# A change to a kernel

A Trainium2 kernel in raw Bass. Each change is traced through the code before it is run; then its result is given, and at the end why.

## The kernel

This version passes the check below. Parts that the changes do not touch are left out, as marked.

~~~python
from contextlib import ExitStack
import math
import concourse.bass as bass
import concourse.mybir as mybir
import numpy as np
F32 = mybir.dt.float32
BF16 = mybir.dt.bfloat16
F16 = mybir.dt.float16
I32 = mybir.dt.int32
ALU = mybir.AluOpType
ACT = mybir.ActivationFunctionType
AX = mybir.AxisListType
P = 128
D = 128
J = 7
U = 4
SCORE, SHARE = 2, 1
EAHEAD = 5
JN = 7
# ... lines 20 to 40 left out
def wait(eng, sem, value, passed=None):
    if isinstance(value, int) and value <= 0:
        return
    eng.wait_ge(sem, value)
    if passed is not None and not isinstance(value, int):
        eng.sem_inc(passed, 1)
class Chain:
    def __init__(self, eng, sem, per=0):
        self.eng, self.sem, self.per, self.base, self.n = eng, sem, per, 0, 0
# ... lines 50 to 57 left out
class Span:
    def __init__(self, blocks):
        self.TN, self.NB = blocks, blocks * UB
PIECES = 32
class Net:
    def __init__(self, nc, args, outs):
# ... lines 64 to 68 left out
        self.NB = self.COLS // J
        self.T = self.NB // U
# ... lines 71 to 75 left out
    def semaphore(self, what):
# ... lines 77 to 86 left out
def rows(table, j=JN):
    n = table.shape[0] // P * P
    return table[0:n].rearrange("(p b j) d -> p b (j d)", p=P, j=j)
def wide(col, n):
    return col.to_broadcast([P, n])
class Chunk:
    def __init__(self, k, t, u, lag=0):
        self.t, self.u = t, u + lag
        self.n = t * UB + self.u
        self.there = not isinstance(t, int) or 0 <= self.n < k.NB
    def slot(self, ring):
        return self.u % ring
    def count(self, per, more):
        return self.n * per + more
# ... lines 101 to 104 left out
class Steps:
    def __init__(self, eng, sem, passed, shared=False):
        self.passed = passed
        self.eng, self.sem, self.shared, self.per, self.chunk, self.n = eng, sem, shared, None, None, 0
# ... lines 109 to 113 left out
    def put(self, *steps):
        steps[-1].then_inc(self.sem, 1)
        self.n += 1
    def land(self):
        wait(self.eng, self.sem, self.chunk.count(self.per, self.n) if self.shared and self.per is not None else self.n)
    def __call__(self, *independent):
        self.put(*independent)
        self.land()
    def before_form_without_wait(self, passed):
        if self.shared and not isinstance(self.chunk.t, int):
# ... lines 124 to 127 left out
class Order:
    def __init__(self, eng, sems, passed):
        self.eng, self.sems, self.passed = eng, sems, passed
        self.count, self.now = [0] * len(sems), 0
# ... lines 132 to 137 left out
        self.count[self.now] = 0
    def put(self, ins):
        ins.then_inc(self.sems[self.now], 1)
        self.count[self.now] += 1
        return self.now, self.count[self.now]
    def land(self, mark):
        self.eng.wait_ge(self.sems[mark[0]], mark[1])
# ... lines 145 to 163 left out
class Places:
    def __init__(self, k, sb, name):
        self.k = k
        COLS, BITS = k.COLS, k.BITS
        self.moves = sb(f"{name}_moves", [P, BITS, COLS], I32)
        self.bits = sb(f"{name}_bits", [P, BITS], I32)
        self.count = sb(f"{name}_count", [P, 1])
        self.row, self.at = sb(f"{name}_row", [P, 1]), sb(f"{name}_at", [P, 1])
# ... lines 172 to 175 left out
    def together(self, dve, step, picked, value, w):
        k = self.k
        COLS = k.COLS
# ... lines 179 to 207 left out
    def place(self, dve, step, base, w):
        COLS = float(self.k.COLS)
# ... lines 210 to 245 left out
def setup(k):
    nc, A = k.nc, k.a
    NB, COLS, T = k.NB, k.COLS, k.T
    early = k.early
    with ExitStack() as c:
        sb = lambda n, s, d=F32: c.enter_context(nc.sbuf_tensor(k.name(n), s, d))
        ps = lambda n: c.enter_context(nc.psum_tensor(k.name(n), [P, 512], F32))
        sem = lambda n: k.semaphore(n)
# ... lines 254 to 257 left out
        a0, a1, count, before = cols("a0"), cols("a1"), cols("count"), cols("before")
# ... lines 259 to 261 left out
        rec = sb("rec", [P, NB, FIELDS, J], I32)
# ... lines 263 to 289 left out
        flat = lambda ap: ap.rearrange("(p c) -> p c", p=P)
# ... lines 291 to 295 left out
        with nc.Block() as b:
            @b.sync
            def _(sp):
                sp.dma_start(dst_i[:], flat(A["dst"][1 : 1 + n_ext])).then_inc(loaded, 16)
                sp.dma_start(nxt_i[:], flat(A["dst"][2 : 2 + n_ext])).then_inc(loaded, 16)
                sp.dma_start(prv_i[:], flat(A["dst"][0:n_ext])).then_inc(loaded, 16)
                sp.dma_start(src_i[:], flat(A["src"])).then_inc(loaded, 16)
                sp.dma_start(w_in[:], A["weight"].rearrange("(p c) o -> p (c o)", p=P)).then_inc(loaded, 16)
                src = A["src"].rearrange("(p b j) -> p b j", p=P, j=J)
                def one(t, u):
                    if isinstance(t, int) and t == 0 and u == UB - 1:
                        with nc.allow_non_contiguous_dma(reason="columns of gains"):
                            for tile, ap in k.raw.loads:
                                sp.dma_start(tile, ap).then_inc(raw_in, 16)
                    ch = Chunk(early, t, u, EAHEAD)
# ... lines 311 to 314 left out
                    if ch.there:
                        wait(sp, got_in[ch.slot(UB)], (ch.use(UB) + 1) * 16 * J)
                        sp.dma_start(rows(k.xsrc)[:, ch.n, :], got[:, ch.slot(UB)].rearrange("p j d -> p (j d)")).then_inc(put_out[ch.slot(UB)], 16)
                walk(early, sp, one, EAHEAD, 0)
# ... lines 319 to 362 left out
            def _(dve):
# ... lines 364 to 459 left out
                dve.wait_ge(counted, NB)
# ... lines 461 to 537 left out
            def _(pe):
# ... lines 539 to 550 left out
                def body(t):
                    for u in range(U):
                        blk = t * U + u
                        chunk(blk, u, isinstance(blk, int) and blk == 0, isinstance(blk, int) and blk == NB - 1)
# ... lines 555 to 571 left out
class LogNorm:
    SETS = 1
    def __init__(self, k, c, i):
# ... lines 575 to 582 left out
        self.s = sb(f"norm{i}", [P, RING, 2, self.SETS, JN])
        self.passed = k.semaphore(f"passed{i}")
        self.radicand, self.logged = k.semaphore(f"radicand{i}"), k.semaphore(f"logged{i}")
        self.guessed = k.semaphore(f"guessed{i}")
        self.rooted, self.applied = k.semaphore(f"rooted{i}"), k.semaphore(f"applied{i}")
# ... lines 588 to 596 left out
    def log(self, act, c):
        i = c.slot(RING)
        flat = lambda t: t[:, i].rearrange("p s j -> p (s j)")
        act.wait_ge(self.radicand, c.count(1, 1))
        act.activation(flat(self.guess), flat(self.rad), ACT.Ln).then_inc(self.logged, 1)
        act.wait_ge(self.logged, c.count(1, 1))
        act.activation(flat(self.guess), flat(self.guess), ACT.Exp, scale=-0.5).then_inc(self.guessed, 1)
# ... lines 604 to 614 left out
    def apply(self, act, c, v, o, n=0, applied=None, skip=0):
# ... lines 616 to 619 left out
        ins.then_inc(applied or self.applied, 1)
    def apply_one(self, act, c, v, o, r, skip=0):
# ... lines 622 to 625 left out
        if r == JN - 1:
            ins.then_inc(self.applied, 1)
class PieceNorm:
    LN_SCALE = 2.0 ** (2.0 / 3.0)
    LIFT = 1.5 * 2.0 ** (1.0 / 3.0)
    def __init__(self, k, c, i, halved=False):
# ... lines 632 to 638 left out
        self.s = sb(f"norm{i}", [P, RING, 2, JN])
        self.radicand, self.logged = k.semaphore(f"radicand{i}"), k.semaphore(f"logged{i}")
        self.guessed = k.semaphore(f"guessed{i}")
        self.rooted, self.applied = k.semaphore(f"rooted{i}"), k.semaphore(f"applied{i}")
# ... lines 643 to 647 left out
    def sums(self, dve, order, c):
        order.land(self.taken)
# ... lines 650 to 658 left out
    def root(self, n, dve, order, c):
# ... lines 660 to 665 left out
        order.land(self.at)
# ... lines 667 to 672 left out
    def apply_one(self, act, c, v, o, r, skip=0):
# ... lines 674 to 677 left out
        if r == JN - 1:
            ins.then_inc(self.applied, 1)
# ... lines 680 to 689 left out
class Norm:
    def __init__(self, k, c, i):
# ... lines 692 to 696 left out
        self.s = sb(f"norm{i}", [P, RING, 3, JN])
        self.passed = k.semaphore(f"passed{i}")
        self.radicand, self.powed = k.semaphore(f"radicand{i}"), k.semaphore(f"powed{i}")
        self.rooted, self.applied = k.semaphore(f"rooted{i}"), k.semaphore(f"applied{i}")
    def stats(self, dve, step, c, row):
# ... lines 702 to 705 left out
        wait(dve, self.applied, c.count(1, 1 - RING))
# ... lines 707 to 716 left out
    def apply(self, act, c, row, o):
# ... lines 718 to 721 left out
        ins.then_inc(self.applied, 1)
class Flow:
# ... lines 724 to 726 left out
        sem = lambda n: k.semaphore(n)
# ... lines 728 to 763 left out
    def run(self, ins, gathers, outs, srcs, weights, dve_stages, act_stages, pool_stages, prep=False, pe_stages=(), sp_stages=(),
# ... lines 765 to 774 left out
        with nc.Block() as b:
            @b.sync
            def _(sp):
                def one(t, u):
                    c = chunk(t, u, LEAD)
                    if c.there:
# ... lines 781 to 786 left out
                        for tile, table in ins:
                            sp.dma_start(tile[:, c.slot(UB)].rearrange("p j d -> p (j d)"),
                                         rows(table)[:, c.n, :]).then_inc(self.loaded[c.slot(UB)], 16)
                    run_stages(sp, sp_stages, t, u)
                    if sp_after and isinstance(t, int) and t == 0 and u in sp_after:
                        sp_after[u](sp)
                    c = chunk(t, u, -DRAIN)
                    if c.there:
                        wait(sp, self.finished, c.count(1, 1), self.passed)
                        for i, table in enumerate(outs):
                            sp.dma_start(rows(table)[:, c.n, :],
# ... lines 798 to 801 left out
                for u in range(RING):
                    sp.wait_ge(self.stored[u], k.NB // RING * 16 * len(outs))
# ... lines 804 to 898 left out
class RowNorm:
    def __init__(self, k, c, i, halved=False):
# ... lines 901 to 904 left out
        self.asked, self.rooted = k.semaphore(f"row_asked{i}"), k.semaphore(f"row_rooted{i}")
    def run(self, dve, step, v, o):
        step(dve.bn_stats(out=self.raw[:], in_=v))
        step(dve.bn_aggr(out=self.mv[:], in_=self.raw[:]))
# ... lines 909 to 921 left out
class Raw:
    def __init__(self, k, c):
        A = k.a
        sb = lambda n, s, d=F32: c.enter_context(k.nc.sbuf_tensor(k.name(n), s, d))
        bc = lambda n: A[n].partition_broadcast(P)
        self.loads = [(k.w_skip[:], A["L0_gnn_W"]), (k.b_skip[:], A["L0_gnn_b"].partition_broadcast(3)),
                      (k.ln_g[:], bc("L0_gnn_ln_gamma")), (k.ln_b[:], bc("L0_gnn_ln_beta"))]
        self.conv = []
        for l in range(k.L):
# ... lines 931 to 935 left out
            for i, (first, n) in enumerate((("L1_gnn_ln_in_g", "L1_gnn_ln_g"), ("L1_gnn_ln_in_b", "L1_gnn_ln_b"))):
                self.loads.append((columns[:, i : i + 1], (A[first] if l == 0 else A[n][l - 1]).unsqueeze(1)))
        self.sage, self.sage_b = sb("raw_sage", [P, 2, D]), sb("raw_sage_b", [3, D])
        self.loads += [(self.sage[:, 0, :], A["L2_gnn_W_l"]), (self.sage[:, 1, :], A["L2_gnn_W_r"]),
                       (self.sage_b[:], A["L2_gnn_b_l"].partition_broadcast(3))]
# ... lines 941 to 946 left out
        for i, n in enumerate(("bq", "bk", "bv", "bskip")):
            self.loads.append((self.angle_b[:, i, :], A["L3_gnn_" + n].partition_broadcast(3)))
        for i in range(3):
            self.loads.append((self.angle_gate[:, i, :],
                               A["L3_gnn_Wbeta"][i * D : (i + 1) * D, :].rearrange("d o -> (d o)").partition_broadcast(P)))
# ... lines 952 to 955 left out
class Prepare:
    def __init__(self, k, c, banks, rooms):
# ... lines 958 to 964 left out
        sem = lambda n: k.semaphore(n)
# ... lines 966 to 968 left out
        L = k.L
        self.only, self.spread, self.minus = scratch(0, [P, L, P]), scratch(0, [P, L, P]), scratch(0, [1, D])
        self.qt, self.kt, self.tmp = scratch(0, [P, 2, D]), scratch(0, [P, 2, X1]), scratch(0, [P, D])
        self.b3, self.rest, self.parts = scratch(1, [3, D]), scratch(1, [3, D]), scratch(1, [3, 3, D])
        self.rows = [scratch(2, [1, 9 * D]) for l in range(L)]
        self.rows_in = sem("rows_in")
        self.full, self.rest_a, self.parts_a = scratch(1, [3, QKV]), scratch(1, [3, QKV]), scratch(1, [3, 3, QKV])
        self.w, self.b = sb("folded", [P, L, CONV_W]), sb("folded_b", [3, L, D], BF16)
# ... lines 977 to 980 left out
    def tensor(self, pe):
# ... lines 982 to 984 left out
        def products(l):
            own_v, q_b, p_k, _ = self.sets[l % 2]
            w, columns = k.raw.conv[l]
            b = self.rows[l]
# ... lines 989 to 1020 left out
        pe.wait_ge(self.rows_in, 16 * 5 * k.L)
        products(0)
        for l in range(k.L):
            if l + 1 < k.L:
                products(l + 1)
            fold(l)
        pe.wait_ge(self.freed, k.L)
# ... lines 1028 to 1031 left out
    def vector(self, dve):
        k, raw = self.k, self.k.raw
        step = Chain(dve, self.done)
        step(dve.memset(self.minus[:], -1.0))
        for l in range(k.L):
# ... lines 1037 to 1042 left out
        for l in range(k.L):
# ... lines 1044 to 1085 left out
    def bring(self, sp):
        A = self.k.a
        for l, b in enumerate(self.rows):
# ... lines 1089 to 1092 left out
    def put_away(self, sp):
        k = self.k
        sp.wait_ge(self.prepared, 1)
        pairs = [(k.conv_w[l], self.w[:, l, :]) for l in range(k.L)] + [(k.conv_b[l], self.b[:, l, :]) for l in range(k.L)]
# ... lines 1097 to 1102 left out
def gcn(k):
    nc, A = k.nc, k.a
    bc = lambda n: A[n].partition_broadcast(P)
    with ExitStack() as c:
        sb = lambda n, s, d=F32: c.enter_context(nc.sbuf_tensor(k.name(n), s, d))
        sem = lambda n: k.semaphore(n)
# ... lines 1109 to 1119 left out
        every = lambda g: g[:].unsqueeze(1).to_broadcast([P, JN, D])
        plain = lambda c: not isinstance(c.n, int) or c.n < k.early.NB
        def pieces(table):
            return table.rearrange("(q r) d -> q r d", q=PIECES)
        def bring(sp, c):
            if plain(c):
                sp.dma_start(xs[:, c.slot(UB)], rows(k.xsrc)[:, c.n, :].rearrange("p (j d) -> p j d", j=J)).then_inc(xs_in[c.slot(UB)], 16)
            if not isinstance(c.n, int) or c.n < PIECES:
# ... lines 1128 to 1130 left out
        def fetch(pool, c):
            i = c.slot(UB)
            wait(pool, n.rec_in[i], (c.use(UB) + 1) * 16, n.passed)
            if not plain(c) and c.n == k.early.NB:
# ... lines 1135 to 1166 left out
        def keep(sp, c):
            wait(sp, edged, c.count(1, 1), n.passed)
            sp.dma_start(rows(k.runs)[:, c.n, :], R(run, c).rearrange("p j d -> p (j d)")).then_inc(put_out[c.slot(RING)], 16)
            with nc.allow_non_contiguous_dma(reason="one of two words"):
                sp.dma_start(k.meta[:, c.n, SRC, :], where[:, c.slot(UB), :, 0].bitcast(I32)).then_inc(src_out[c.slot(UB)], 16)
        def kept(sp):
            for u in range(RING):
                sp.wait_ge(put_out[u], k.NB // RING * 16)
# ... lines 1175 to 1179 left out
        def residual(dve, step, c):
            v = R(y, c)
            dve.wait_ge(first.applied, c.count(1, 1))
            step(dve.tensor_tensor(v, v, every(k.ln_g), ALU.mult))
            step(dve.tensor_tensor(v, v, every(k.ln_b), ALU.add))
# ... lines 1185 to 1197 left out
        n.z_free = first.applied
# ... lines 1199 to 1201 left out
        n.run([], [], [k.res, k.tab[1]], lambda c: [R(summed, c)], [k.w_skip],
# ... lines 1203 to 1210 left out
        turned1, copied1, made1, ready, put = [sem(x) for x in ("turned1", "copied1", "made1", "ready", "put")]
        p_j, p_t, p_z = n.p_t[0][0], n.p_t[1][0], n.p_m[0]
        dinv = hint[:, 1:2]
        with nc.Block() as b:
            @b.gpsimd
            def _(pool):
# ... lines 1217 to 1222 left out
                for norm in norms:
                    norm.root(pool)
                pool.wait_ge(ready, 1)
                for table, tile in ((k.res, z), (k.tab[1], o)):
# ... lines 1227 to 1242 left out
            def _(dve):
# ... lines 1244 to 1253 left out
                step(dve.tensor_tensor(z[:], z[:], k.ln_g[:], ALU.mult))
                step(dve.tensor_tensor(z[:], z[:], k.ln_b[:], ALU.add))
# ... lines 1256 to 1260 left out
class Coef:
# ... lines 1262 to 1274 left out
    def piece(self, n, dve, order, c, same, scored, exp_in, exped, shares):
# ... lines 1276 to 1281 left out
        else:
            order.land(self.at)
        if n == 1:
            dve.wait_ge(scored, c.count(J, J))
            self.at = order.put(dve.tensor_tensor_scan(self.flat(m[:]), self.flat(self.neg[:]), self.flat(self.A[:, i]), 0.0, ALU.add, ALU.max))
# ... lines 1287 to 1294 left out
        elif n == 5:
            self.at = order.put(dve.tensor_tensor_scan(self.flat(z[:]), self.flat(self.f[:]), self.flat(self.a[:]), 0.0, ALU.mult, ALU.add))
# ... lines 1297 to 1311 left out
    def flat(self, t):
        return t.rearrange("p h j -> p (h j)")
# ... lines 1314 to 1318 left out
    def level(self, n, step, dve, i, same):
        H = self.H
        wide3 = lambda s: s.unsqueeze(1).to_broadcast([P, H, J])
        flat = lambda t: t.rearrange("p h j -> p (h j)")
        step.land()
        if n == 0:
            step.put(dve.tensor_scalar(self.neg[:, :, 1:], wide3(same), -LOW, LOW, ALU.mult, ALU.add))
        elif n == 1:
            step.put(dve.tensor_tensor_scan(flat(self.m[:]), flat(self.neg[:]), flat(self.A[:, i]), 0.0, ALU.add, ALU.max))
# ... lines 1328 to 1335 left out
        elif n == 5:
            step.put(dve.tensor_tensor_scan(flat(self.z[:]), flat(self.f[:]), flat(self.a[:]), 0.0, ALU.mult, ALU.add))
# ... lines 1338 to 1356 left out
        sem(x) for x in ("rowed", "exped", "exp_in", "turned", "weighed", "untangled", "msummed", "mdone")]
# ... lines 1358 to 1412 left out
            for g in groups:
                o = part(out, g)
                step(dve.tensor_tensor(o, part(head, g), each(was, g, W), ALU.mult))
                dve.wait_ge(summed, g + 1)
                step(dve.tensor_tensor(o, o, ps_o[g][:, 0 : n * W].rearrange("p (h w) -> p h w", h=n), ALU.add))
def conv(k, l, table, out):
# ... lines 1419 to 1424 stand in the diff
        psum = lambda n: c.enter_context(nc.psum_tensor(k.name(n), [P, 512], F32))
        rec = tile("rec", [P, UB, FIELDS, J], I32)
        xs = tile("xs", [P, UB, J, X1])
        xd = tile("xd", [P, UB, J, D])
        own = tile("own", [P, 2, J, D])
        xt = tile("xt", [P, 2, 2 * D])
# ... lines 1431 to 1433 left out
        if last:
            y2 = tile("y2", [P, RING, J, D])
        co = Coef(tile, H)
        norm = PieceNorm(k, c, 0)
        norm2 = PieceNorm(k, c, 1) if last else None
# ... lines 1439 to 1449 left out
        exp_in, exped, shares, weighted = [sem(n) for n in ("exp_in", "exped", "shares", "weighted")]
        st_turned, st_copied, m_made, own_made = [sem(n) for n in ("st_turned", "st_copied", "m_made", "own_made")]
        state_done, z_done, begun = [sem(n) for n in ("state_done", "z_done", "begun")]
        in_order = [sem(f"in_order{i}") for i in range(2)]
        e_out, resid = [sem(n) for n in ("e_out", "resid")]
        lined, passed = sem("lined"), sem("passed")
# ... lines 1456 to 1462 stand in the diff
        STORE, ADD = (7 if last else 4), -8
        own_rows = (0, 1, 3, 4, 5)
        targets = [j for j in range(J) if j not in own_rows]
        GOT = 16 * (J + len(targets))
        xd_in = [sem(f"xd_in{u}") for u in range(UB)]
        xd_filled = sem("xd_filled")
        halves = lambda t: t.rearrange("p (h x) -> p h x", h=H)
        state_of = lambda r, j: halves(st[:, r, j, 0 : 2 * D])
        flat = lambda t: t.rearrange("p j d -> p (j d)")
        every = lambda g: g[:].unsqueeze(1).to_broadcast([P, JN, D])
# ... lines 1473 to 1482 left out
        behind = lambda c, i: column(k, c.t, c.u - SCORE, 0, i - 1)
        with nc.Block() as b:
            @b.sync
            def _(sp):
                for u in range(RING):
                    sp.sem_inc(stored[u], 16)
# ... lines 1489 to 1494 stand in the diff
                        sp.dma_start(rec[:, c.slot(UB)].rearrange("p f j -> p (f j)"),
                                     k.meta[:, c.n].rearrange("p f j -> p (f j)")).then_inc(rec_in[c.slot(UB)], 16)
                        wait(sp, turned, c.count(J, (1 - UB) * J), passed)
                        for a, z_ in ((0, 2), (3, 6)):
                            sp.dma_start(xd[:, c.slot(UB), a:z_, :].rearrange("p j d -> p (j d)"),
                                         rows(table)[:, c.n, a * D : z_ * D]).then_inc(xd_in[c.slot(UB)], 16)
                    c = Chunk(k, t, u, 2)
                    if c.there:
                        wait(sp, turned, c.count(J, 1 + J), passed)
                        sp.dma_start(flat(own[:, c.slot(2)]), rows(table)[:, c.n, :]).then_inc(own_in[c.slot(2)], 16)
                    c = Chunk(k, t, u)
                    if c.there:
                        wait(sp, state_done, c.count(J, J), passed)
                        sp.dma_start(rows(k.states)[:, c.n, :], st[:, c.slot(RING)].rearrange("p j x -> p (j x)")).then_inc(kept[c.slot(RING)], 16)
                    c = Chunk(k, t, u, -STORE)
                    if c.there:
                        wait(sp, finished, c.count(1, 1), passed)
                        sp.dma_start(rows(out)[:, c.n, :], flat(o[:, c.slot(RING)])).then_inc(stored[c.slot(RING)], 16)
                walk(k, sp, one, EAHEAD, STORE)
                for u in range(RING):
                    sp.wait_ge(kept[u], k.NB // RING * 16)
                    sp.wait_ge(stored[u], k.NB // RING * 16 + 16)
            @b.gpsimd
            def _(pool):
                def one(t, u):
                    c, c8, i = Chunk(k, t, u), Chunk(k, t, u, ADD), u % UB
                    if c.there:
                        wait(pool, rec_in[i], (c.use(UB) + 1) * 16, passed)
                    for j in range(J):
                        if last and j == 6 and c8.there:
                            wait(pool, lined, c8.count(1, 1), passed)
# ... lines 1526 to 1531 stand in the diff
                        if j in targets:
# ... lines 1533 to 1538 stand in the diff
                    own_c, own_i = behind(c, i)
                    if not (c.there or own_c.there):
                        return
                    if i == 0 and c.there:
                        pe.wait_ge(xd_filled, c.count(1, 1))
                    if own_i == 0 and own_c.there:
# ... lines 1545 to 1571 left out
                def one(t, u):
                    for j in range(J):
                        for shift, step in ((1, turn), (0, product)):
                            c, i = column(k, t, u, SCORE, j + shift)
                            step(c, i)
                        for shift, step in ((-1, turn_state), (-2, value)):
                            c, i = column(k, t, u, 0, j + shift)
                            if c.there:
                                step(c, i)
                pe.wait_ge(w_in, 16 * len(w_loads))
                walk(k, pe, one, SCORE + 1, 1)
            @b.scalar
            def _(act):
# ... lines 1585 to 1609 left out
                def one(t, u):
                    mid, c1, c3, c5, c6 = [Chunk(k, t, u, lag) for lag in (SHARE, -1, -3, -5, -6)]
                    for j in range(J):
# ... lines 1613 to 1617 left out
                        for shift, step in ((-1, carry_state), (1, weigh)):
                            c, i = column(k, t, u, 0, j + shift)
                            if c.there:
                                step(c, i)
                        if j == 0 and c3.there:
                            norm.log(act, c3)
                        if j >= 3 and c3.there:
                            target = y2[:, c3.slot(RING)] if last else o[:, c3.slot(RING)]
                            if j == 3 and not last:
                                wait(act, stored[c3.slot(RING)], c3.use(RING) * 16 + 16)
                            apply(c3, norm, part(c3, 2), target, range(2 * (j - 3), min(2 * (j - 2), J)),
                                  0 if last else 1)
# ... lines 1630 to 1633 left out
                        if last and c6.there and j < 3:
# ... lines 1635 to 1637 left out
                        if last and c5.there and j == 3:
                            norm2.log(act, c5)
                walk(k, act, one, SCORE + 1, 6 if last else 3)
            @b.vector
            def _(dve):
                begin = Chain(dve, begun)
                if last:
                    dve.wait_ge(w_in, 16 * len(w_loads))
# ... lines 1646 to 1648 left out
                if not last:
# ... lines 1650 to 1658 left out
                def score(c, j):
                    if j == 0:
                        order.land(at["weight"])
# ... lines 1662 to 1670 left out
                def fill(n, c):
# ... lines 1672 to 1675 left out
                    else:
                        order.land(at["filled"])
# ... lines 1678 to 1685 left out
                def add_state(c, j):
                    if j == 0:
                        order.land(at["beside"])
# ... lines 1689 to 1700 left out
                    dve.wait_ge(m_made, c.count(J, j + 1))
                    dve.scalar_tensor_tensor(v, p_m[two(c, j)][:, 0:D], field(c, END)[:, j : j + 1], v, ALU.mult, ALU.add).then_inc(z_done, 1)
                def positive(c):
                    dve.wait_ge(z_done, c.count(J, J))
                    at["positive"] = order.put(dve.scalar_tensor_tensor(part(c, 3), part(c, 2), 0.0, part(c, 3), ALU.max, ALU.add))
                def negative(c):
# ... lines 1707 to 1721 stand in the diff
                    dve.tensor_copy(st[:, r, :, 2 * D : 2 * D + H], co.m[:, :, 1:].rearrange("p h j -> p j h"))
                    at["beside"] = order.put(dve.tensor_copy(st[:, r, :, 2 * D + H : KEPT], co.z[:, :, 1:].rearrange("p h j -> p j h")))
                def one(t, u):
                    ahead, mid, c, c1, c2, c3, c4, c5 = [Chunk(k, t, u, lag) for lag in (SCORE, SHARE, 0, -1, -2, -3, -4, -5)]
                    early = Chunk(k, t, u, SCORE + 1)
                    order.begin(u)
                    if ahead.there:
                        weight(ahead)
                    for j in range(J):
# ... lines 1731 to 1736 left out
                        if c3.there and j in (1, 2):
                            norm.root((j - 1) * 3, dve, order, c3)
                        if last and c5.there and j in (5, 6):
                            norm2.root((j - 5) * 3, dve, order, c5)
                        if last and c5.there and j == 1:
# ... lines 1742 to 1744 left out
                        if c3.there and j == 1:
                            norm.root(1, dve, order, c3)
                        if last and c5.there and j == 5:
                            norm2.root(1, dve, order, c5)
                        if c2.there and j == 6:
                            norm.sums(dve, order, c2)
                        if mid.there and j in (0, 1, 4, 5):
                            level({0: 1, 1: 3, 4: 5, 5: 7}[j], mid)
                        cz, i = column(k, t, u, 0, j - 2)
                        if cz.there:
                            add_own(cz, i)
                        if c3.there and j == 1:
# ... lines 1757 to 1764 stand in the diff
                        if j == (0 if last else 3) and c2.there:
                            negative(c2)
                        if j == 2 and c1.there:
                            positive(c1)
                        if j == 5 and c2.there:
                            dve.wait_ge(resid, c2.count(1, 1))
                            norm.stats(dve, order, part(c2, 2))
                    if mid.there:
                        beside(mid)
                walk(k, dve, one, SCORE + 1, 5 if last else 3)
# ... lines 1775 to 1779 left out
        at = sb("at", [P, H * D])
# ... lines 1781 to 1783 left out
        of = mt
        cleared, fetched = sem("cleared"), sem("fetched")
        with nc.Block() as b:
            @b.gpsimd
            def _(pool):
# ... lines 1789 to 1795 left out
                pool.indirect_dma_start(also[:], None, k.res, row, bounds_check=k.NR - 1, oob_is_err=False).then_inc(fetched, 16)
# ... lines 1797 to 1801 left out
        norms = [RowNorm(k, c, i) for i in range(2 if last else 1)]
        with nc.Block() as b:
# ... lines 1804 to 1819 left out
            def _(dve):
# ... lines 1821 to 1825 left out
                dve.nop().then_inc(f_low, 1)
                dve.wait_ge(f_exp, 1)
                step(dve.scalar_tensor_tensor(zf[:], zf[:], 0.0, ef[:], ALU.max, ALU.add))
                step(dve.tensor_tensor(zf[:], zf[:], p_m[1][:, D : 2 * D], ALU.add))
                norms[0].run(dve, step, zf[:], of[:])
                if not last:
# ... lines 1832 to 1838 stand in the diff
            @b.gpsimd
            def _(pool):
                for norm_ in norms:
                    norm_.root(pool)
                pool.wait_ge(f_out, 1)
                pool.indirect_dma_start(out, bass.IndirectOffsetOnAxis(ap=k.join_row[:], axis=0), of[:], None,
                                        bounds_check=k.NR - 1, oob_is_err=False).then_inc(f_put, 16)
                pool.wait_ge(f_put, 16)
def sage(k):
    nc, A = k.nc, k.a
    table, out = k.tab[0], k.tab[1]
    with ExitStack() as c:
        sb = lambda n, s, d=F32: c.enter_context(nc.sbuf_tensor(k.name(n), s, d))
        sem = lambda n: k.semaphore(n)
# ... lines 1853 to 1855 left out
        w_loads = [(wt[:].rearrange("p s d -> p (s d)"), k.sage_w), (k.b_rows[:].rearrange("p r d -> p (r d)"), k.sage_b),
                   (gb[:, 0, :], A["L2_gnn_gamma"].unsqueeze(0)), (gb[:, 1, :], A["L2_gnn_beta"].unsqueeze(0))]
        def load_weights(sp):
            for tile, ap in w_loads:
# ... lines 1860 to 1883 left out
        def keep(sp, c):
            wait(sp, edged, c.count(1, 1), n.passed)
            sp.dma_start(rows(k.runs)[:, c.n, :], R(run, c).rearrange("p j d -> p (j d)")).then_inc(put_out[c.slot(RING)], 16)
        def kept(sp):
            for u in range(RING):
                sp.wait_ge(put_out[u], k.NB // RING * 16)
# ... lines 1890 to 1918 left out
        def sums(pe, c):
            pe.wait_ge(both, c.count(1, 1))
            first = isinstance(c.n, int) and c.n == 0
            final = isinstance(c.n, int) and c.n == k.NB - 1
# ... lines 1923 to 1931 left out
        n.run([(own, table)], [(xs, table, SRC)], [out], lambda c: [R(mean, c), own[:, c.slot(UB)]], [wt[:, 0, :], wt[:, 1, :]],
              [(3, edges), (-1, length), (-2, scale)], [(-3, square_scaled), (0, square), (-1, log)], [],
              prep=True, pe_stages=[(-3, sums)], sp_stages=[(3, keep)], begin=begin, sp_end=kept,
              sp_begin=load_weights, pe_begin=lambda pe: pe.wait_ge(w_in, 16 * len(w_loads)))
# ... lines 1936 to 1941 left out
        turned1, copied1, made1, asked1, rooted1, ready1, put = [
            sem(x) for x in ("turned1", "copied1", "made1", "asked1", "rooted1", "ready1", "put")]
# ... lines 1944 to 2031 left out
def batch_norm(k):
    nc = k.nc
    with ExitStack() as c:
        sb = lambda n, s, d=F32: c.enter_context(nc.sbuf_tensor(k.name(n), s, d))
        sem = lambda n: k.semaphore(n)
# ... lines 2037 to 2044 left out
        norm, far_norm = Norm(k, c, 0), RowNorm(k, c, 1)
# ... lines 2046 to 2051 left out
        flat = lambda t: t.rearrange("p j d -> p (j d)")
        block = lambda table, c: rows(table)[:, k.NB - 1 - c.n, :]
# ... lines 2054 to 2056 left out
        with nc.Block() as b:
            @b.sync
            def _(sp):
                def one(t, u):
                    c = Chunk(k, t, u, LEAD)
                    if c.there:
                        i = c.slot(UB)
                        wait(sp, held, c.count(1, 1 - UB), passed)
                        sp.dma_start(flat(x0[:, i]), block(k.tab[1], c)).then_inc(loaded[i], 16)
                        sp.dma_start(flat(x1[:, i]), block(k.tab[0], c)).then_inc(loaded[i], 16)
                        sp.dma_start(mask[:, i, :], k.inner[:, k.NB - 1 - c.n, :]).then_inc(loaded[i], 16)
                    c = Chunk(k, t, u, -2)
                    if c.there:
                        r = c.slot(RING)
                        wait(sp, norm.applied, c.count(1, 1), passed)
                        sp.dma_start(block(k.res, c), flat(o[:, r])).then_inc(stored[r], 16)
                        wait(sp, held, c.count(1, 1), passed)
                        sp.dma_start(block(held_rows, c), flat(h[:, r])).then_inc(held_out[r], 16)
                walk(k, sp, one, LEAD, 2)
                for u in range(RING):
                    sp.wait_ge(stored[u], k.NB // RING * 16)
                    sp.wait_ge(held_out[u], k.NB // RING * 16)
            @b.tensor
            def _(pe):
# ... lines 2081 to 2088 left out
                def total(c, g):
                    a, z = GROUPS[g]
                    y = p_y[c.slot(2)][g]
                    wait(pe, norm.applied, c.count(1, -1))
                    pe.matmul(y[:, 0 : (z - a) * D], k.ident[:], flat(x1[:, c.slot(UB), a:z, :]), start=True, stop=False)
# ... lines 2094 to 2107 left out
            def _(act):
# ... lines 2109 to 2115 left out
                def one(t, u):
# ... lines 2117 to 2121 left out
                    if c.there:
                        wait(act, stored[c.slot(RING)], c.use(RING) * 16)
                        wait(act, h_in, c.count(1, 1 - RING))
                        norm.apply(act, c, row(c), o[:, c.slot(RING)])
                walk(k, act, one, 1, 1)
            @b.gpsimd
            def _(pool):
                last = bass.IndirectOffsetOnAxis(ap=k.last_place[:], axis=0)
                for i, table in enumerate((k.tab[1], k.tab[0])):
                    pool.indirect_dma_start(far[:, i, :], None, table, last).then_inc(far_in, 16)
                far_norm.root(pool)
                def one(t, u):
                    c = Chunk(k, t, u)
                    if c.there:
                        norm.root(pool, c)
                    c = Chunk(k, t, u, -1)
                    if c.there:
                        r = c.slot(RING)
                        pool.wait_ge(norm.applied, c.count(1, 1))
# ... lines 2141 to 2145 left out
            def _(dve):
# ... lines 2147 to 2154 left out
                def one(t, u):
                    c = Chunk(k, t, u)
                    if c.there:
                        stats.at(c)
                        dve.wait_ge(made, c.count(NG, NG))
                        norm.stats(dve, stats, c, row(c))
# ... lines 2161 to 2172 left out
def angle(k):
    nc, A = k.nc, k.a
    H, W, V = H_A, W_A, V_A
    table = k.res
    with ExitStack() as c:
        sb = lambda n, s, d=F32: c.enter_context(nc.sbuf_tensor(k.name(n), s, d))
        sem = lambda n: k.semaphore(n)
# ... lines 2180 to 2213 left out
        flat = lambda t: t.rearrange("p j d -> p (j d)")
        every = lambda g: g[:].unsqueeze(1).to_broadcast([P, J, D])
        two, four = lambda c, j: (c.u * J + j) % 2, lambda c, j: (c.u * J + j) % 4
        w_loads = [(w_all[:], k.angle_w), (b_all[:], k.angle_b), (k.ln_g[:], A["L3_gnn_ln_gamma"].partition_broadcast(P)),
                   (k.ln_b[:], A["L3_gnn_ln_beta"].partition_broadcast(P))]
        with nc.Block() as b:
            @b.sync
            def _(sp):
                def one(t, u):
                    c = Chunk(k, t, u, EAHEAD)
# ... lines 2224 to 2228 left out
                    if c.there:
                        wait(sp, turned, c.count(J, (1 - RING) * J), passed)
                        sp.dma_start(flat(edge[:, c.slot(RING)]), rows(A["edge"])[:, c.n, :]).then_inc(edge_in[c.slot(RING)], 16)
                        sp.dma_start(flat(xd[:, c.slot(RING)]), rows(k.runs)[:, c.n, :]).then_inc(edge_in[c.slot(RING)], 16)
                        wait(sp, resid, c.count(1, 1 - UB), passed)
                        sp.dma_start(flat(own[:, c.slot(UB)]), rows(table)[:, c.n, :]).then_inc(own_in[c.slot(UB)], 16)
                    c = Chunk(k, t, u)
                    if c.there:
                        wait(sp, state_done, c.count(1, 1), passed)
                        sp.dma_start(rows(k.angles)[:, c.n, :], flat(st[:, c.slot(UB)])).then_inc(kept[c.slot(UB)], 16)
# ... lines 2239 to 2242 left out
                for tile, ap in w_loads:
                    sp.dma_start(tile, ap).then_inc(w_in, 16)
                walk(k, sp, one, EAHEAD, 4)
# ... lines 2246 to 2248 left out
            def _(pool):
                def one(t, u):
# ... lines 2251 to 2255 left out
                    if done.there:
                        wait(pool, node_in[done.slot(RING)], (done.use(RING) + 1) * 16, passed)
                        wait(pool, second.applied, done.count(1, 1), passed)
# ... lines 2259 to 2267 left out
                for u in range(RING):
                    pool.wait_ge(put_out[u], k.NB // RING * 16 * J)
            @b.tensor
            def _(pe):
# ... lines 2272 to 2293 left out
                def one(t, u):
                    for j in range(J):
                        for shift, step in ((1, turn), (0, product)):
                            c, i = column(k, t, u, SCORE, j + shift)
                            if c.there:
                                step(c, i)
                pe.wait_ge(w_in, 16 * len(w_loads))
                walk(k, pe, one, SCORE + 1, 0)
            @b.scalar
            def _(act):
# ... lines 2304 to 2317 left out
                def one(t, u):
                    mid, c1, c2, c3, c4, c5 = [Chunk(k, t, u, lag) for lag in (SHARE, -1, -2, -3, -4, -5)]
                    for j in range(J):
# ... lines 2321 to 2323 left out
                        for shift, step in ((1, carry), (0, values)):
                            c, i = column(k, t, u, SCORE, j + shift)
# ... lines 2326 to 2342 left out
                        if j in (5, 6) and c1.there:
                            if j == 5:
                                act.wait_ge(gated, c1.count(1, 1))
                                wait(act, first.applied, c1.count(1, -1))
# ... lines 2347 to 2353 left out
            def _(dve):
# ... lines 2355 to 2357 left out
                dve.wait_ge(w_in, 16 * len(w_loads))
                begin(dve.tensor_scalar(k.ln_g[:], k.ln_g[:], 0.5, None, ALU.mult))
                begin(dve.tensor_scalar(k.ln_b[:], k.ln_b[:], 0.5, None, ALU.mult))
# ... lines 2361 to 2367 left out
                def reduce(c, j):
                    order.land(at["prod"])
                    dve.tensor_reduce(co.A[:, c.slot(2), :, 1 + j : 2 + j], heads(prod[:, two(c, j), :], W), AX.X, ALU.add).then_inc(scored, 1)
                def keep(c, j):
                    i = c.slot(UB)
                    prev = value_of(i, j - 1) if j else value_of((i - 1) % UB, J - 1)
                    if j:
                        order.land(at["state"])
# ... lines 2376 to 2379 left out
                def add_state(c, j):
                    v = value_of(c.slot(UB), j)
                    order.land(at["kept"])
# ... lines 2383 to 2389 left out
                def logit(n, c):
# ... lines 2391 to 2396 left out
                    order.land(at["logit"])
# ... lines 2398 to 2403 left out
                def beta(n, c):
                    g = gate[:, c.slot(2)]
                    if n == 0:
                        dve.wait_ge(gate_out, c.count(1, 1))
                        at["beta"] = order.put(dve.tensor_scalar(g[:, 0], g[:, 0], 1.0, None, ALU.add))
                        return
                    order.land(at["beta"])
                    if n == 1:
                        at["beta"] = order.put(dve.reciprocal(g[:, 1], g[:, 0]))
                    elif n == 2:
                        at["beta"] = order.put(dve.tensor_tensor(g[:, 2], g[:, 1], field(c, END), ALU.mult))
                    elif n == 3:
                        dve.tensor_tensor(g[:, 2], field(c, END), g[:, 2], ALU.subtract).then_inc(gated, 1)
                def mix(c):
# ... lines 2418 to 2421 left out
                    for i in range(J + 1):
# ... lines 2423 to 2429 left out
                        if i > 0:
                            if i < J:
                                order.land(mixed_at[i - 1])
# ... lines 2433 to 2436 left out
                def affine(n, c):
                    v = e[:, c.slot(RING)]
                    if n == 0:
                        dve.wait_ge(first.applied, c.count(1, 1))
                        at["affine"] = order.put(dve.tensor_tensor(v, v, every(k.ln_g), ALU.mult))
                        return
                    order.land(at["affine"])
                    if n == 1:
                        at["affine"] = order.put(dve.tensor_tensor(v, v, every(k.ln_b), ALU.add))
                    elif n == 2:
                        dve.wait_ge(own_in[c.slot(UB)], (c.use(UB) + 1) * 16)
                        dve.scalar_tensor_tensor(v, v, 0.0, own[:, c.slot(UB)], ALU.max, ALU.add).then_inc(resid, 1)
                def spread(c):
                    r = c.slot(UB)
                    v = value_of(r, slice(None)).rearrange("p j (h v) -> p j h v", h=H)
                    order.land(co.at)
# ... lines 2453 to 2456 left out
                def one(t, u):
                    ahead, mid, c, c1, c2, c3, c4, c5 = [Chunk(k, t, u, lag) for lag in (SCORE, SHARE, 0, -1, -2, -3, -4, -5)]
# ... lines 2459 to 2461 left out
                    for j in range(J):
                        if mid.there and j in (0, 1, 4, 5, 6):
                            level({0: 0, 1: 2, 4: 4, 5: 6, 6: 8}[j], mid)
                        if c.there:
                            if j == 0:
                                order.land(at["spread"])
# ... lines 2468 to 2472 left out
                        if c1.there and j in (4, 5):
                            beta((j - 4) * 3, c1)
# ... lines 2475 to 2484 left out
                        if c1.there and j == 4:
                            beta(1, c1)
# ... lines 2487 to 2494 left out
                        if c1.there and j == 4:
                            beta(2, c1)
# ... lines 2497 to 2502 left out
                        if c4.there and j in (1, 3, 4):
                            affine({1: 0, 3: 1, 4: 2}[j], c4)
                        if c2.there and j == 0:
                            first.sums(dve, order, c2)
                        if c4.there:
                            if j == 5:
                                dve.wait_ge(resid, c4.count(1, 1))
                                second.stats(dve, order, e[:, c4.slot(RING)])
                            if j == 6:
                                second.sums(dve, order, c4)
# ... lines 2513 to 2526 left out
        mt, zf, mf, of, gf = sb("mt", [P, D]), sb("zf", [P, D + 1]), sb("mf", [P, D]), sb("of", [P, D]), sb("gf", [P, 2])
# ... lines 2528 to 2543 left out
        with nc.Block() as b:
# ... lines 2545 to 2557 left out
            def _(dve):
# ... lines 2559 to 2569 left out
                step(dve.scalar_tensor_tensor(of[:], zf[:, 0:D], gf[:, 1:2], mf[:], ALU.mult, ALU.add))
                norms[0].run(dve, step, of[:], of[:])
                step(dve.tensor_tensor(of[:], of[:], k.ln_g[:], ALU.mult))
                step(dve.tensor_tensor(of[:], of[:], k.ln_b[:], ALU.add))
                step(dve.scalar_tensor_tensor(of[:], of[:], 0.0, mine[:], ALU.max, ALU.add))
                norms[1].run(dve, step, of[:], of[:])
                dve.nop().then_inc(f_out, 1)
            @b.gpsimd
            def _(pool):
# ... lines 2579 to 2581 left out
                pool.indirect_dma_start(k.out, bass.IndirectOffsetOnAxis(ap=k.head_out[:], axis=0), of[:], None,
                                        bounds_check=k.NR - 1, oob_is_err=False).then_inc(f_put, 16)
                pool.wait_ge(f_put, 16)
def build(nc, args, out, n_nodes):
# ... lines 2586 to 2592 left out
    k.res = dram("res", [k.NR, D])
# ... lines 2594 to 2597 left out
    k.inner = dram("inner", [P, k.NB, J], I32)
    k.angles = dram("angles", [k.NR, KEPT_A])
    k.L = args["L1_gnn_Wq"].shape[0]
    k.conv_w = [dram(f"conv_w{l}", [P, CONV_W]) for l in range(k.L)]
    k.conv_b = [dram(f"conv_b{l}", [3, D], BF16) for l in range(k.L)]
    k.sage_w, k.sage_b = dram("sage_w", [P, 2 * D]), dram("sage_b", [3, GROUPS[0][1] * D], BF16)
    k.angle_w, k.angle_b = dram("angle_w", [P, ANGLE_W]), dram("angle_b", [3, QKV + D + 1], BF16)
    k.meta = dram("meta", [P, k.NB, FIELDS, J], I32)
    with ExitStack() as c:
# ... lines 2607 to 2614 left out
        k.ln_g, k.ln_b = sb("ln_g", [P, D]), sb("ln_b", [P, D])
# ... lines 2616 to 2630 left out
        for l in range(k.L):
# ... lines 2632 to 2664 left out
~~~

## The check

Each version is built for the chip and then run in the instruction-level simulator with its race detector on. The run must end, and the outputs must be finite and agree with the reference within bounds. A version can fail by a data race, a semaphore race, a deadlock, NaN or inf, wrong values, a read of memory that it has not written, or a refusal by the build. The simulator fills memory that was never written with NaN and refuses most reads of bytes that still belong to an earlier tile.

## Change 1, to the kernel above

~~~diff
--- before.py
+++ after.py
@@ -1419,6 +1419,7 @@
     nc = k.nc
     H = 2
     last = l == k.L - 1
+    shift = l == 0 and not last
     with ExitStack() as c:
         tile = lambda n, s, d=F32: c.enter_context(nc.sbuf_tensor(k.name(n), s, d))
         sem = lambda n: k.semaphore(n)
@@ -1456,7 +1457,11 @@
         w_in = sem("w_in")
         w_loads = [(k.w_all[:], k.conv_w[l]), (k.b_msg[:], k.conv_b[l])]
         if last:
-            w_loads += [(k.ln_g[:], k.a["L1_gnn_ln_g"][l].partition_broadcast(P)), (k.ln_b[:], k.a["L1_gnn_ln_b"][l].partition_broadcast(P))]
+            w_loads += [(k.ln_g[:], k.a["L1_gnn_ln_g"][l].partition_broadcast(P))]
+        if shift:
+            beta = tile("beta", [P, J, D])
+            shifted = sem("shifted")
+            beta_in = sem("beta_in")
         finished = (norm2 if last else norm).applied
         recf = rec[:].bitcast(F32)
         scale = float(D) ** -0.5
@@ -1489,6 +1494,9 @@
                 for tile, ap in w_loads:
                     sp.dma_start(tile, ap).then_inc(w_in, 16)
                 def one(t, u):
+                    if shift and u == 1 - EAHEAD:
+                        for j in range(J):
+                            sp.dma_start(beta[:, j, :], k.a["L1_gnn_ln_b"][k.L - 1].partition_broadcast(P)).then_inc(beta_in, 16)
                     c = Chunk(k, t, u, EAHEAD)
                     if c.there:
                         wait(sp, resid, c.count(1, 1 - UB), passed)
@@ -1526,6 +1534,10 @@
                             pool.dma_start(flat(y2[:, c8.slot(RING)]), rows(k.res)[:, c8.n, :], accum_op=ALU.add).then_inc(added[c8.slot(RING)], 16)
                         if not c.there:
                             continue
+                        if shift and j == 6:
+                            if isinstance(t, int) and t == 0 and u == 0:
+                                pool.wait_ge(beta_in, 16 * J)
+                            pool.dma_start(rows(k.res)[:, c.n, :], flat(beta), accum_op=ALU.add).then_inc(shifted, 16)
                         wait(pool, scored, c.count(J, j + 1 - 3 * J), passed)
                         pool.indirect_dma_start(xs[:, i, j, 0:D], None, table,
                                                 bass.IndirectOffsetOnAxis(ap=rec[:, i, SRC, j : j + 1], axis=0)).then_inc(got_in[i], 16)
@@ -1533,6 +1545,8 @@
                             pool.indirect_dma_start(xd[:, i, j, :], None, table,
                                                     bass.IndirectOffsetOnAxis(ap=rec[:, i, PLACE, j : j + 1], axis=0)).then_inc(got_in[i], 16)
                 walk(k, pool, one, 0, -ADD if last else 0)
+                if shift:
+                    pool.wait_ge(shifted, 16 * k.NB)
             @b.tensor
             def _(pe):
                 def turn(c, i):
@@ -1707,15 +1721,10 @@
                     order.land(at["positive"])
                     dve.wait_ge(e_out, c.count(1, 1))
                     dve.scalar_tensor_tensor(part(c, 2), e[:, c.slot(2)], 1.0, part(c, 3), ALU.min, ALU.add).then_inc(resid, 1)
-                def affine(n, c):
+                def affine(c):
                     v = y2[:, c.slot(RING)]
-                    if n == 0:
-                        dve.wait_ge(norm.applied, c.count(1, 1))
-                        at["affine"] = order.put(dve.tensor_tensor(v, v, every(k.ln_g), ALU.mult))
-                        return
-                    order.land(at["affine"])
-                    if n == 1:
-                        dve.tensor_tensor(v, v, every(k.ln_b), ALU.add).then_inc(lined, 1)
+                    dve.wait_ge(norm.applied, c.count(1, 1))
+                    dve.tensor_tensor(v, v, every(k.ln_g), ALU.mult).then_inc(lined, 1)
                 def beside(c):
                     r = c.slot(RING)
                     wait(dve, kept[r], c.use(RING) * 16)
@@ -1757,8 +1766,8 @@
                             norm.root(2, dve, order, c3)
                         if last and c5.there and j == 5:
                             norm2.root(2, dve, order, c5)
-                        if last and c4.there and j < 2:
-                            affine(j, c4)
+                        if last and c4.there and j == 0:
+                            affine(c4)
                         if last and c5.there and j == 0:
                             dve.wait_ge(added[c5.slot(RING)], (c5.use(RING) + 1) * 16)
                             norm2.stats(dve, order, y2[:, c5.slot(RING)])
@@ -1832,7 +1841,6 @@
                     step(dve.memset(of[:, 0:1], 1.0))
                 if last:
                     step(dve.tensor_tensor(of[:], of[:], k.ln_g[:], ALU.mult))
-                    step(dve.tensor_tensor(of[:], of[:], k.ln_b[:], ALU.add))
                     step(dve.tensor_tensor(of[:], of[:], also[:], ALU.add))
                     norms[1].run(dve, step, of[:], of[:])
                 dve.nop().then_inc(f_out, 1)
~~~

### Trace

1. The hunks in order.
 - `shift = l == 0 and not last`: a new Python name in `conv`.
 - `w_loads` of the last layer loses `k.ln_b`. When `shift` holds there is a new SBUF tile `beta` [P, J, D] and the semaphores `shifted` and `beta_in`.
 - SP: seven broadcast loads into `beta`, at `u == 1 - EAHEAD`.
 - Pool: at `j == 6`, an accumulating DMA `beta` -> `rows(k.res)[:, c.n, :]`, with a wait on `beta_in` first at t=0, u=0.
 - Pool: after the walk, `pool.wait_ge(shifted, 16 * k.NB)`.
 - DVE `affine`: two instructions become one, incrementing `lined`.
 - Its call site: `j < 2` becomes `j == 0`.
 - Tail: the `k.ln_b` add on `of` is removed.

2. Can the name `shift` be captured wrongly? `for shift, step in ...` occurs in the `one` functions of PE and ACT, where it is a local of those functions. The SP and Pool `one` bodies bind no `shift`, so they read the flag from `conv`. That closes on the printed loops.

3. Does `beta` fit? It takes 7*128*4 = 3584 bytes per partition and exists only when `last` is false. The last layer allocates `y2 = tile("y2", [P, RING, J, D])`, which is RING times 3584, plus the buffers of `norm2`, and that layer builds. The non-last layer has neither. For semaphores, two are added where `norm2` brings the last layer `radicand`, `logged`, `guessed`, `rooted` and `applied`. Both close on `norm2 = PieceNorm(k, c, 1) if last else None`, so far as printed.

4. The SP loads. 1 - EAHEAD = -4. With `walk(k, sp, one, EAHEAD, STORE)` the lead is 5 and chunk n = t*UB + u + 5 must start at 0, so the lead calls are u = -5, -4, ..., -1 if they run with t = 0. The body of `walk` is left out. The code `self.u = u + lag` and `0 <= self.n < k.NB` fits that form, and u is then -4 exactly once. Each load writes `beta[:, j, :]`, [128, 128], from `partition_broadcast(P)` of a D-long row, the same source form that the old load of `ln_b` used. Together they bring `beta_in` to 16*7 = 112.

5. Can Pool's wait on `beta_in` stall or be skipped? It stands in `t == 0 and u == 0`, after `if not c.there: continue`, at j = 6. Other code tests the same condition for a first trip: `isinstance(t, int) and t == 0 and u == UB - 1`, and `isinstance(c.n, int) and c.n == 0`. That points to a first trip with integer t.
 SP reaches u=-4 after handling chunk 0 only, whose wait `resid, c.count(1, 1 - UB)` has a nonpositive value and is skipped. Nothing SP needs before the loads depends on Pool. The value 112 is the full count of all seven loads, so the warning in the Trainium skill's DMA page about two DMAs sharing a semaphore does not bite: no partial total is used. Later blocks follow that wait on the same Pool sequencer. No deadlock and no read of unwritten `beta`.

6. Legality of the accumulate. The Trainium skill's DMA page gives accumulation during DMA to GpSimd only; this one is on Pool. The same page speaks of accumulates into HBM as well as SBUF, so a DRAM destination is allowed. Both sides are fp32: `beta` takes the default of `tile`, and `k.res` is made by `dram("res", [k.NR, D])`. Shapes are [128, 896] on both sides. `flat(beta)` calls `rearrange` on the tensor itself rather than on `beta[:]`, where nearby calls pass a slice. Is that accepted? The Bass description writes `tensor.rearrange("(a b) c -> a b c", b=128)` on a tensor, which supports it; a small doubt about the handle remains.

7. Are accumulates ordered against other accesses of `k.res`? The skill warns that another write to the same bytes during an accumulate is lost. Block n touches only `[:, n, :]`, so blocks 0, 1, ..., NB-1 are disjoint and no element is named twice in one DMA. Earlier writers are in `gcn`: the `outs` list `[k.res, k.tab[1]]`, whose stores are drained by `sp.wait_ge(self.stored[u], ...)`, and the join-row scatter, whose final wait is left out. Later readers are the last layer's `accum_op=ALU.add` into `y2` and the `also` gather. Before layer 0's block ends, Pool waits for `shifted` at 16*NB, the full sum over all increments. Within layer 0's main block the printed loads of `xd`, `own` and `xs` use `table` and the stores use `out` and `k.states`; the `also` gather from `k.res` stands after that block; which tables the caller passes is left out, but `k.res` must survive to the last layer in the passing code, so it is no `out`.

8. Does 16*NB overrun a semaphore? `angle` already waits on `put_out[u]` for NB // RING * 16 * J, which for RING = 4 would be 28*NB. The value of RING is not printed; nothing suggests overflow.

9. `affine` for a middle chunk c4. Formerly j=0 multiplied and j=1 added and incremented `lined`. Now j=0 waits `norm.applied` at n+1, multiplies and increments `lined` once. Pool still waits `lined, c8.count(1, 1)`, so the count matches. The old j=0 put on `order` goes away together with its `land`, and the printed users of `at["affine"]` in `conv` are all removed. For `v` the new instruction needs only ACT's write, covered by the wait on `norm.applied`. The next reader of `y2` is the accumulate, behind `lined`, then `norm2.stats`, behind `added`. Closed.

10. Values in the main rows. Before: y*g + b, then + res. Now: y*g + (res + b), with b added once to every block because `shift` holds for one layer. Only fp32 rounding changes. If L were 1, `shift` would be false and b would be lost; `products(l + 1)`, `self.sets[l % 2]` and `A[n][l - 1]` are written for several layers. The size is not printed.

11. Tail values. `of * g` then adds `also`, gathered from `k.res` by `row`. That must be a row in the shifted range. `rows` covers NR // P * P rows, and its p, b, j view needs that to be P*NB*J. The join rows go into tables laid out by edge places, so they appear to lie inside, although the index computation is left out. The `of` add vanishes and `also` carries b instead; the `gcn` tail wrote its join rows before layer 0. So b reaches them once too.

12. Removed loads of `k.ln_b`: do others rely on them? `len(w_loads)` drives the `w_in` waits, so the count follows. `angle` loads `k.ln_b` anew before halving it. No printed reader in `conv` remains.

13. Weighing. The riskiest new access is the accumulate into `k.res` beside its later readers; `pool.wait_ge(shifted, 16 * k.NB)` closes it, and `pool.wait_ge(beta_in, 16 * J)` closes its source. Remaining doubts, in the order they would be met, are `flat(beta)` on a bare tensor, the unseen `walk`, and join rows outside the shifted range. None is shown to fail, so the forecast is a pass.

Verdict before the run: it passes the check (chance of passing: 77 in 100).

### Result

The version passed the check.

## Why change 1 passed

A near version deadlocked:

~~~text
DeadlockException: Deadlock detected!
simulate(): machine quiescent with 23 timeline(s) still parked — deadlock:
  Core 0: PE waits for DVE, DVE waits for PL, PL waits for SP, SP waits for PE.
  The program has branches, so an instruction said to be still to come may never run.
  Core 0: PE is stuck at I-17220 (Matmult, kernel.py:1562): xd_filled_406 (Sem167) is 0 and must be >= 1. DVE I-22215 (CopyPredicated, kernel.py:1695) would add 1, but comes 3 instructions after I-22210, where DVE is stuck; 23 more instructions would add to it.
  Co
~~~

From that version to this one:

~~~diff
--- before.py
+++ after.py
@@ -1495,5 +1495,5 @@
                     sp.dma_start(tile, ap).then_inc(w_in, 16)
                 def one(t, u):
-                    if shift and isinstance(t, int) and t == 0 and u == 0:
+                    if shift and u == 1 - EAHEAD:
                         for j in range(J):
                             sp.dma_start(beta[:, j, :], k.a["L1_gnn_ln_b"][k.L - 1].partition_broadcast(P)).then_inc(beta_in, 16)
~~~

The easiest place to break was where SP issues the `beta` loads. At `j == 6` of its first chunk Pool stops at `pool.wait_ge(beta_in, 16 * J)`, 112, before that column's gather.

The version that ran into deadlock loaded `beta` at t = 0, u = 0. SP must first pass `wait(sp, turned, c.count(J, 1 + J), passed)` for the own chunks: lag 2 gives n = 0 at u = -2, so `turned` must reach 8, and n = 1 at u = -1, so 15. PE is stuck with `xd_filled_406` at 0, needing 1. DVE, which would add it, waits for Pool, likely for chunk 0's `got_in`, whose seventh `xs` gather stands behind the `beta_in` wait. Pool waits for SP and SP for PE: the message's ring.

With `if shift and u == 1 - EAHEAD:` the loads issue at u = -4. Only u = -5 came before, with chunk 0: `resid` asks for 1 - UB and `turned` for 7(1 - UB), neither positive, so both are skipped. The lag-2 chunk is n = -3 and absent.

The rule comes from the code: SP runs its trips in order, so a load that Pool needs in chunk 0 must precede SP's first wait that depends on that chunk. The message confirms the ring.

On a chip. No chip run of this version is shown, and a pass in the simulator leaves that open.

The trace in hindsight. The forecast was right. Step 5 decided it: SP reaches the loads at u = -4 after chunk 0 alone, without needing Pool. It named only the `resid` wait; the `turned` wait of the same trip, 7(1 - UB), is skipped too. 

Step 13 ranked the accumulate into `k.res` as riskiest, while the near run shows the placement of the loads was.

Step 4 rested on the unseen `walk` and on UB, whose value is not printed; at t = 0 the value does not matter. Steps 7, 8, 10 and 11 leaned on left-out callers, sizes or indices. The pass settles `flat(beta)` and the space at the build, and in the simulator the order on `k.res`; the join rows it settles only within the check's bounds.

To carry over. When a wait is added on one engine for a load issued by another engine's pipelined loop, list every wait the issuing engine passes before that load, lead trips included, and check that none needs work standing behind the new wait.
